# A change to a kernel

A Trainium2 kernel in raw Bass. Each change is traced through the code before it is run; then its result is given, and at the end why.

## The inputs

From the reference program:

~~~python
kernel_name = 'mk_seq_postln_d1_jaxref_r8_03d467'
~~~

The reference program's inputs, by name, type and shape:

~~~text
L0_attn_x: float32 [1, 2048, 128]
L0_attn_W_in: float32 [784, 128]
L0_attn_dt_W: float32 [16, 16]
L0_attn_dt_b: float32 [16]
L0_attn_A_log: float32 [16]
L0_attn_D_param: float32 [16]
L0_attn_W_out: float32 [128, 128]
L0_attn_norm_w: float32 [128]
L0_ffn_keys: float32 [16, 128]
L0_ffn_w1: float32 [16, 512, 128]
L0_ffn_b1: float32 [16, 512]
L0_ffn_w2: float32 [16, 128, 512]
L0_ffn_b2: float32 [16, 128]
L0_ffn_rw: float32 [16, 128]
L0_ffn_rb: float32 [16]
~~~

## The kernel

This version passes the check below. Parts that the changes do not touch are left out, as marked.

~~~python
from contextlib import ExitStack
import numpy as np
import concourse.bass as bass
from concourse import mybir
ALU = mybir.AluOpType
ACT = mybir.ActivationFunctionType
AX_X = mybir.AxisListType.X
F32 = mybir.dt.float32
BF16 = mybir.dt.bfloat16
I32 = mybir.dt.int32
U32 = mybir.dt.uint32
P = 128
D = 128
S = 2048
# ... lines 15 to 17 left out
NC = P // Q
# ... lines 19 to 24 left out
E, TOPK, F = 16, 4, 512
# ... lines 26 to 28 left out
NF, NM = S * TOPK // P, E // 2
NBLK = NF + NM
EARLY = 5
NE = (EARLY * 2 * P * TOPK - E * (P - 1)) // P + 1
# ... lines 33 to 35 left out
WB = F + FB + D
GT = 2
NG = NT // GT
ROW = D + 3 * TOPK
RA, RI, RG = D, D + TOPK, D + 2 * TOPK
SKIP = float(4 * S * TOPK)
# ... lines 42 to 89 left out
def const_table():
# ... lines 91 to 93 left out
    cols["before"] = (p < np.arange(P)[None]) * 1.0
    cols["eids"] = np.tile(np.arange(E), (P, TOPK)) * 1.0
    cols["ebase"] = np.tile(np.arange(E) * S, (P, 1)) * 1.0
    cols["tokid"] = (np.arange(NT)[None] * P + p)[:, :, None] * TOPK + np.arange(TOPK)[None, None] * 1.0
    cols["tokid"] = cols["tokid"].reshape(P, NT * TOPK)
# ... lines 99 to 118 left out
def small_table(dt_b, a_log, d_param, rb, norm_w):
    p = np.arange(P)[:, None]
    def rep(v):
        return np.broadcast_to(v[None, :], (P, v.shape[0]))
    same = (p // Q) == (np.arange(P)[None] // Q)
# ... lines 124 to 129 left out
def block_and_moe(nc, d, debug=None):
    at, _ = const_table()
    with ExitStack() as ctx:
# ... lines 133 to 177 left out
        before = sb("before", [P, P], BF16)
        ones16 = sb("ones16", [P, P], BF16)
        def ring(n, name, shape, dt=F32):
# ... lines 181 to 198 left out
        gd, ge = two("gd", [P, NC, TOPK]), two("ge", [P, NC, TOPK])
        gsum, gr = two("gsum", [P, NC]), two("gr", [P, NC])
        oh, ohs = two("oh", [P, NC, TOPK, E], BF16), two("ohs", [P, NC, TOPK, E])
        base = [sb(f"base{i}", [P, E]) for i in range(2)]
        pos = two("pos", [P, NC, E])
        sli = sb("sli", [P, NT, TOPK], I32)
# ... lines 205 to 226 left out
        sel8 = two("sel8", [P, 2, TOPK])
# ... lines 228 to 238 left out
        y4 = [group_view(w1f, 0, g, TOPK * D) for g in range(NG)]
# ... lines 240 to 245 left out
        late = bank[1]
# ... lines 247 to 257 left out
        def out_rows(q):
            return late[:, q * DE:q * DE + D]
        xrows = nc.dram_tensor("xrows", (E * S, ROW), F32, kind="Internal").ap()
        yrows = nc.dram_tensor("yrows", (S * TOPK, D), F32, kind="Internal").ap()
# ... lines 262 to 286 left out
        sent, sent2 = sems("sent", TOPK), sems("sent_late", TOPK)
# ... lines 288 to 304 left out
        def pair(stage, m_, first=0):
# ... lines 306 to 315 left out
        def _(sp):
# ... lines 317 to 327 left out
            sp.dma_start(xrows.rearrange("(e r) w -> r e w", e=E)[0:P, :, :],
                         zrow[:].unsqueeze(1).broadcast_to([P, E, ROW])).then_inc(zero_out, 16)
# ... lines 330 to 335 left out
            for k in range(TOPK):
                sp.wait_ge(sent[k], 16 * 2 * EARLY)
            def rows_in(s):
# ... lines 339 to 341 left out
                if b.peeled and b.off == NE:
                    sp.wait_ge(tab_done, 2)
                    for k in range(TOPK):
# ... lines 345 to 359 left out
            for g in range(NG):
                sp.dma_start(y4[g], yrows.rearrange("(g t p k) d -> g p t (k d)", g=NG, t=GT, k=TOPK)[g]
# ... lines 362 to 369 left out
        def _(pe):
            mm = pe.matmul
# ... lines 372 to 374 left out
            def dt_products(g):
# ... lines 376 to 378 left out
                for t in range(lo, hi):
                    if t % 4 == 0:
                        pe.wait_ge(ld[f"xT{t // 4}"], 16)
                    m = mm(bank[DT_BANKS[g]][:, t * H:(t + 1) * H], xT_all[:, t * P:(t + 1) * P], wdt[:, :], start=True, stop=True)
                m.then_inc(dtp_mm, 1)
            def decays(g):
# ... lines 385 to 393 left out
                mm(decay_sums(g)[:, 0:w], sm("decay"), dAg, start=True, stop=True)
                for k in range(2):
                    mm(chunk_totals(g, k), chunk[:, k, :], dAg, start=True, stop=True)
                for s in range(2):
                    for q in range(NC):
                        m = mm(decay_sums(g)[s * Q:(s + 1) * Q, w + q * w // 2:w + (q + 1) * w // 2].rearrange(
                            "p (m h) -> p m h", h=H), sm("decay")[:, q * Q:(q + 1) * Q], by_pair[:, :, s, :],
                            start=True, stop=True, skip_group_check=True)
                m.then_inc(dec_mm, 1)
            def key_sums(_):
                pe.wait_ge(kw_dve, 1)
                mm(bank[5][:, 16:16 + E], ones[:, :], kw[:, :], start=True, stop=True).then_inc(ksq_mm, 1)
            def z_products(g):
# ... lines 407 to 409 left out
                for k in range(g * ZG, min(g * ZG + ZG, NT)):
                    pe.wait_ge(xTp_pool, k // 4 + 1)
                    m = mm(bank[Z_BANKS[g]][:, (k - g * ZG) * D:(k - g * ZG + 1) * D], xTp[:, k, :], winT[:, 640:768],
                           start=True, stop=True)
                m.then_inc(z_mm, 1)
            def key_squares(_):
# ... lines 416 to 419 left out
                mm(bank[5][:, 16:16 + E], ones[:, :], ksq[:, :], start=True, stop=True)
                pe.wait_ge(kw_dve, 2)
                mm(bank[5][:, 32:32 + E], wonat[:, :], idkw[:, D:DE], start=True, stop=True).then_inc(ksq_mm, 1)
            def project(t):
                after(s1["b_act"], t)
                pe.wait_ge(s1["cb_act"], t + 1)
                mm(bank[0][:, 0:D], xT_all[:, t * P:(t + 1) * P], winT[:, 0:D], start=True, stop=True)
# ... lines 427 to 431 left out
            def project_cb(t):
# ... lines 433 to 436 left out
                for k, c0 in enumerate((384, 512, 128, 256)):
                    m = mm(bank[2][:, k * P:(k + 1) * P], winT[:, c0:c0 + P], xT_all[:, t * P:(t + 1) * P],
                           start=True, stop=True)
                m.then_inc(s1["cbt_mm"], 1)
            def scores(t):
# ... lines 442 to 447 left out
                for j in range(2):
                    for q in range(NC):
                        for r, b in enumerate(score_banks):
                            rows = slice(r * HR * NS, (r + 1) * HR * NS)
                            m = mm(bank[b][q * Q:(q + 1) * Q, j * P:(j + 1) * P], c_[rows, 2 + j, q * Q:(q + 1) * Q],
                                   cbd[t % 2][rows, j, q, :], start=True, stop=True, skip_group_check=True)
                m.then_inc(s1["sc_mm"], 1)
            def states(t):
                if t == 0:
                    pe.wait_ge(ts_dve, 1)
                pe.wait_ge(s1["b_act"], t + 1)
                after(s1["sm1_dve"], t)
                after(s1["ds_dve"], t // 2)
                for g in range(2 * H // 4):
                    j, r = divmod(g, 4)
                    to = states_at[r * HR * NS:(r + 1) * HR * NS, j * Q:(j + 1) * Q].rearrange("p (a s x) -> p a s x", a=2, s=2)
                    m = mm(to[:, :, t % 2, :], bs[t % 2][:, g * 32:(g + 1) * 32],
                           xz[t % 4][:, g * 32:(g + 1) * 32].rearrange("p (a x) -> p a x", a=2), start=True, stop=True, skip_group_check=True)
                m.then_inc(s1["st_mm"], 1)
            def y_cross(m_):
                if m_ == 0:
                    pe.wait_ge(fE_act, 1)
                    pe.wait_ge(fC_act, 1)
                pe.wait_ge(s1["e_act"], m_ + 1)
                pe.wait_ge(s1["cb_act"], 2 * m_ + 2)
                pe.wait_ge(s1["yit_act"], 2 * m_ + 2)
                for j in range(2):
                    for q in range(NC):
                        for s in range(2):
                            m = mm(bank[5][s * Q:(s + 1) * Q, q * D + j * 64:q * D + (j + 1) * 64],
                                   cb[(2 * m_ + s) % 4][:, j, q * Q:(q + 1) * Q], hs[m_ % 2][:, s * NC + q, j, :],
                                   start=(j == 0 and q == 0), stop=False, skip_group_check=True)
                m.then_inc(s1["yc_mm"], 1)
            def y_intra(t):
                pe.wait_ge(s1["xz_dve"], t + 1)
                if t % 2:
                    pe.wait_ge(s1["yit_act"], t)
                else:
                    after(s1["y_dve"], t // 2)
                if t == 0:
                    pe.wait_ge(kb_done, 1)
                    pe.wait_ge(wo_done0, 2)
                for a in (0, 2, 1, 3):
                    if a < 2:
                        pe.wait_ge(s1[f"sm{a}_dve"], t + 1)
                    for c_ in range(4):
                        h = 4 * a + c_
                        m = mm(turned_y[32 * c_:32 * c_ + NC * HD, a * Q:(a + 1) * Q], xz[t % 4][:, h * NC * HD:(h + 1) * NC * HD],
                               sc[t % 4][:, a % 2 * 8 + a // 2 * 2 + c_ // 2 * 4 + c_ % 2, :], start=True, stop=True, skip_group_check=True)
                m.then_inc(s1["yi_mm"], 1)
            def y_back(m_):
                pick = ident.rearrange("p (c z q w) -> p q c z w", c=4, z=2, q=NC)[:, :, :, 0, :]
                pe.wait_ge(s1["yit_act"], 2 * m_ + 2)
                for a in range(4):
                    for s in range(2):
                        y = bank[5][s * Q:(s + 1) * Q, 0:NC * D].rearrange("p (q a c w) -> p q a c w", q=NC, a=4, c=4)
                        m = mm(y[:, :, a, :, :], yiT[s][:, a * Q:(a + 1) * Q], pick, start=False, stop=(a == 3),
                               skip_group_check=True)
                m.then_inc(s1["y_mm"], 1)
            def skip_products(m_):
                if m_ == 0:
                    pe.wait_ge(wxd_done, 1)
                    pe.wait_ge(wo_done0, 2)
                for q in range(NC):
                    mm(bank[5][:, 256 + q * D:256 + (q + 1) * D], xTp[:, 2 * m_ + q, :], wxd[:, :], start=False, stop=True,
                       skip_group_check=True)
            def y_transpose(m_):
                if m_ == 0:
                    pe.wait_ge(fC_act, 3)
                    pe.wait_ge(ts_dve, 3)
                pe.wait_ge(s1["yg_dve"], m_ + 1)
                after(s1["base_dve"], m_)
                for q in range(NC):
                    m = pe.transpose(late[:, q * D:(q + 1) * D], yg[m_ % 2][:, q, :], ident)
                m.then_inc(s1["yt_mm"], 1)
            def out_product(m_):
                if m_ == 0:
                    pe.wait_ge(wo_done0, 2)
                    pe.wait_ge(ld["idn"], 16)
                pe.wait_ge(s1["yt_act"], m_ + 1)
                for q in range(NC):
                    mm(late[:, q * DE:(q + 1) * DE], xTp[:, 2 * m_ + q, :], idkw[:, :], start=True, stop=False)
                    m = mm(late[:, q * DE:(q + 1) * DE], yT[m_ % 2][:, q, :], woutn[:, :], start=False, stop=True)
                m.then_inc(s1["wo_mm"], 1)
            def positions(m_):
                if m_ == 0:
                    pe.wait_ge(bf_done, 1)
                pe.wait_ge(s1["oh_dve"], m_ + 1)
                if m_ < NP - 2:
# ... lines 537 to 552 stand in the diff
            mm(bank[5][:, 0:H], dtlow[:, 0:D], dtlow[:, D:D + H], start=True, stop=True).then_inc(wc_mm, 1)
            pe.wait_ge(wc_cp, 1)
            pe.wait_ge(ld["small"], 16)
            pe.wait_ge(ones_dve, 1)
            key_sums(0)
            dt_products(0)
            for g in range(NZ - 2):
                z_products(g)
            decays(0)
            for g in range(NZ - 2, NZ):
                z_products(g)
            project_cb(0)
            dt_products(1)
            project(0)
            project_cb(1)
            states(0)
            scores(0)
            decays(1)
            project(1)
            project_cb(2)
            decays(2)
            key_squares(0)
            states(1)
            def early_blocks():
                pe.wait_ge(c1, 13)
                mm(early_tab.rearrange("p (k b) -> p k b", k=2), ones[:, :], dg[:, 0:2, 0:NE], start=True, stop=True
                   ).then_inc(tb0_mm, 1)
            def blocks():
                pe.wait_ge(c2, LINKS_DG)
                mm(bank[5][:, 64:64 + 4 * NBP], ones[:, :], dg[:].rearrange("p k b -> p (k b)"),
                   start=True, stop=True).then_inc(tb_mm, 1)
            for s in range(1, NP):
                tile(scores, 2 * s - 2, first=2)
                pair(y_cross, s - 2, first=0)
                pair(skip_products, s - 2, first=0)
                pair(y_back, s - 2, first=0)
                tile(project_cb, 2 * s, first=4)
                tile(states, 2 * s - 1, first=3)
                tile(y_intra, 2 * s - 2)
                pair(positions, s - 3)
                tile(scores, 2 * s - 1)
                tile(project, 2 * s, first=2)
                pair(y_transpose, s - 2)
                tile(project_cb, 2 * s + 1, first=3)
                pair(out_product, s - 2)
                tile(project, 2 * s + 1, first=3)
                tile(states, 2 * s, first=2)
                tile(y_intra, 2 * s - 1)
            def rows_transpose(b):
                pe.wait_ge(got[b.slot(RB)], b.rows_got(RB))
                if b.had(1):
                    pe.wait_ge(s3["bt_act"], b.back(1).count())
                pe.transpose(turned_rows(), xb[b.slot(RB)][:, 0:D], ident).then_inc(s3["bt_mm"], 1)
            def hidden(b):
                u, w = b.slot(2), w1c[b.slot(RB)]
                pe.wait_ge(s3["bt_act"], b.count())
                pe.wait_ge(s3["w1_dve"], b.count())
                if b.had(2):
                    pe.wait_ge(s3["ht_act"], b.back(2).count())
                if b.mixed():
                    for f in range(FB):
                        for h, wh in enumerate((w, w1d[b.slot(RB)])):
                            m = mm(hidden_bank(u)[:, f * P + h * HB:f * P + (h + 1) * HB], wh[:, f * P:(f + 1) * P],
                                   xbT[u][:, h * HB:(h + 1) * HB], start=True, stop=True, skip_group_check=True)
                    m.then_inc(s3["h_mm"], 1)
                    return
                for f in range(FB):
                    m = mm(hidden_bank(u)[:, f * P:(f + 1) * P], w[:, f * P:(f + 1) * P], xbT[u][:, :], start=True, stop=True)
                m.then_inc(s3["h_mm"], 1)
            def expert_out(b):
                u = b.slot(2)
                if b.mixed():
                    ex = expert_at(mybir.EngineType.PE, b.entry(0))
                    pe.wait_ge(s3["w2_act"], b.off - NF + 1)
                    pe.wait_ge(s3["ht_act"], b.count())
                    pe.wait_ge(s3["yb_dve"], b.back(2).count())
                    for f in range(FB):
                        for h in range(2):
                            m = mm(out_bank(u)[h * HB:(h + 1) * HB, :], hT[u][:, f * P + h * HB:f * P + (h + 1) * HB],
                                   w2d[u][:, f, :] if h else w2s[:, bass.ds(ex, 1), f, :], start=(f == 0), stop=(f == FB - 1),
                                   skip_group_check=True)
# ... lines 634 to 639 left out
                for f in range(FB):
                    m = mm(out_bank(u), hT[u][:, f * P:(f + 1) * P], w2s[:, bass.ds(ex, 1), f, :],
# ... lines 642 to 691 left out
            for g in range(NG):
                mm(bank[g][:, 0:GT * D].rearrange("p (t d) -> p t d", t=GT), ident,
                   rows_all[:, g * GT:(g + 1) * GT, 0:D], start=True, stop=False)
                if g < NG - 1:
                    mm(bank[NG - 1][:, 0:GT * D].rearrange("p (t d) -> p t d", t=GT), ident,
                       rows_all[:, g * GT:(g + 1) * GT, 0:D], start=True, stop=True)
            for g in range(NG):
                pe.wait_ge(y4in[g], 16)
                for k in (2, 3):
                    mm(bank[g][:, 0:GT * D].rearrange("p (t d) -> p t d", t=GT), ident,
                       y4[g][:, :, k * D:(k + 1) * D], start=False, stop=False)
                pe.wait_ge(sf["c_fin"], g + 1)
                mm(bank[g][:, 0:GT * D].rearrange("p (t d) -> p t d", t=GT), ident, s4[g],
                   start=False, stop=True).then_inc(sf["sum_fin"], 1)
        @block.vector
        def _(ve):
# ... lines 708 to 713 left out
            def skip_weights(_):
                ve.wait_ge(ld["win"], 16)
                tt(wxd[:].rearrange("p (h w) -> p h w", h=H), winT[:, 0:D].rearrange("p (h w) -> p h w", h=H),
                   sm("D_param").unsqueeze(2).broadcast_to([P, H, HD]), ALU.mult).then_inc(wxd_done, 1)
# ... lines 718 to 735 left out
            def row_constants(_):
                ve.wait_ge(ld["cst"], 16)
                ve.tensor_copy(before[:], c("before"))
                ve.tensor_copy(ones16[:], ones[:]).then_inc(bf_done, 1)
                ve.tensor_copy(rows_all[:, :, RI:RG], c("tokid").rearrange("p (t k) -> p t k", t=NT))
            def dt_inputs(g):
# ... lines 742 to 744 left out
                tt(dtu[:, lo:hi, :], bank[DT_BANKS[g]][:, lo * H:hi * H].rearrange("p (t h) -> p t h", t=n),
                   sm("dt_b").unsqueeze(1).broadcast_to([P, n, H]), ALU.add).then_inc(dtu_dve, 1)
# ... lines 747 to 749 left out
            def dt_steps(g):
# ... lines 751 to 757 left out
                stt(out=dA[:, lo:hi, :], in0=dts[:, lo:hi, :], scalar=-1.0,
                    in1=expA[:].unsqueeze(1).broadcast_to([P, n, H]), op0=ALU.mult, op1=ALU.mult).then_inc(dA_dve, 1)
# ... lines 760 to 779 left out
            def take_x(t):
# ... lines 781 to 783 left out
                tt(xz[t % 4][:].rearrange("p (h q w) -> p q h w", h=H, q=NC),
                   by_head(bank[0][:, 0:D]).unsqueeze(1).broadcast_to([P, NC, H, HD]),
                   fBz[:, t, :, :].unsqueeze(3).broadcast_to([P, NC, H, HD]), ALU.mult).then_inc(s1["xz_dve"], 1)
# ... lines 787 to 797 left out
            def causal(t, r):
# ... lines 799 to 801 left out
                tt(sc[t % 4][:, r * HH:(r + 1) * HH, :].rearrange("p (b h) i -> p b h i", b=2),
                   two_banks.rearrange("p b (h i) -> p b h i", h=H // 4),
                   sm("causal").unsqueeze(1).unsqueeze(1).broadcast_to([P, 2, H // 4, Q]), ALU.mult).then_inc(s1[f"sm{r}_dve"], 1)
# ... lines 805 to 808 left out
            def y_scale(m_):
# ... lines 810 to 812 left out
                tt(yr[m_ % 2][:].rearrange("p q (h w) -> p q h w", h=H),
                   bank[5][:, 0:NC * D].rearrange("p (q h w) -> p q h w", q=NC, h=H),
                   fC[:, :, m_, :].unsqueeze(3).broadcast_to([P, NC, H, HD]), ALU.mult).then_inc(s1["ys_dve"], 1)
# ... lines 816 to 860 left out
            def key_bias(m_):
                ve.wait_ge(s1["xq_dve"], m_ + 1)
                tt(kbx[m_ % 2][:], kb[:].unsqueeze(1).broadcast_to([P, NC, E]),
                   xq[m_ % 2][:].unsqueeze(2).broadcast_to([P, NC, E]), ALU.add).then_inc(s1["kl_dve"], 1)
            def logits(m_):
                root_of_var(m_)
                ve.wait_ge(s1["kl_dve"], m_ + 1)
                for q in range(NC):
                    m = stt(out=lg[m_ % 2][:, q, :], in0=late[:, q * DE + D:(q + 1) * DE], scalar=rv[m_ % 2][:, q:q + 1],
# ... lines 870 to 881 left out
            def below_best(m_):
                ve.wait_ge(s1["mx_dve"], m_ + 1)
                after(s1["ge_act"], m_ - 1)
                tt(gd[m_ % 2][:], v8[m_ % 2][:, :, 0:TOPK], v8[m_ % 2][:, :, 0:1].broadcast_to([P, NC, TOPK]),
                   ALU.subtract).then_inc(s1["gd_dve"], 1)
            def one_hot(m_):
                ve.wait_ge(s1["ix_dve"], m_ + 1)
                after(s1["pos_mm"], m_ - 1)
                tt(oh[m_ % 2][:], c("eids").rearrange("p (k e) -> p k e", k=TOPK).unsqueeze(1).broadcast_to([P, NC, TOPK, E]),
                   i8[m_ % 2][:, :, 0:TOPK].unsqueeze(3).broadcast_to([P, NC, TOPK, E]), ALU.is_equal).then_inc(s1["oh_dve"], 1)
            def pack_ids(m_):
                ve.wait_ge(s1["ix_dve"], m_ + 1)
                ve.tensor_copy(rows_all[:, 2 * m_:2 * m_ + 2, RA:RI], i8[m_ % 2][:, :, 0:TOPK]).then_inc(s1["pk_dve"], 1)
            def next_base(m_):
                now = c("ebase") if m_ == 0 else base[m_ % 2][:]
                tt(base[(m_ + 1) % 2][:], late[:, 320:320 + E], now, ALU.add).then_inc(s1["base_dve"], 1)
            def place(m_):
# ... lines 899 to 901 left out
                tt(pos[m_ % 2][:], late[:, 288:288 + NC * E].rearrange("p (q e) -> p q e", q=NC),
                   now.unsqueeze(1).broadcast_to([P, NC, E]), ALU.add).then_inc(s1["pl_dve"], 1)
                next_base(m_)
            def slots(m_):
                ve.wait_ge(s1["pl_dve"], m_ + 1)
                tt(ohs[m_ % 2][:], oh[m_ % 2][:], pos[m_ % 2][:].unsqueeze(2).broadcast_to([P, NC, TOPK, E]),
# ... lines 908 to 911 left out
            def gates(m_):
# ... lines 913 to 920 left out
                tt(rows_all[:, 2 * m_:2 * m_ + 2, RG:ROW], ge[m_ % 2][:], gr[m_ % 2][:].unsqueeze(2).broadcast_to([P, NC, TOPK]),
# ... lines 922 to 1098 left out
            def picks():
# ... lines 1100 to 1102 left out
                mark(tt(cnn[:], eeq[:].unsqueeze(1).broadcast_to([P, 2, E]), own[:], ALU.mult))
# ... lines 1104 to 1149 left out
            def ids(b):
# ... lines 1151 to 1156 left out
                stt(out=sel8[u][:], in0=x[:, RA:RI].unsqueeze(1).broadcast_to([P, 2, TOPK]), scalar=eid,
# ... lines 1158 to 1315 left out
        def _(ac):
# ... lines 1317 to 1390 left out
            def yT_copy(m_):
                ac.wait_ge(s1["yt_mm"], m_ + 1)
                after(s1["wo_mm"], m_ - 1)
                act(yT[m_ % 2][:].rearrange("p q d -> p (q d)"), late[:, 0:NC * D], cp).then_inc(s1["yt_act"], 1)
# ... lines 1395 to 1411 left out
            def ids_packed(m_):
                ac.wait_ge(s1["ix_dve"], m_ + 1)
                act(rows_all[:, 2 * m_:2 * m_ + 2, RA:RI], i8[m_ % 2][:, :, 0:TOPK], cp).then_inc(s1["pk_act"], 1)
# ... lines 1415 to 1568 left out
        def _(po):
# ... lines 1570 to 1580 left out
            def send_one(m_, i):
                g, k = 2 * m_ + i // TOPK, i % TOPK
# ... lines 1583 to 1600 left out
            def send(m_):
                ready(m_)
                for i in range(2 * TOPK):
# ... lines 1604 to 1616 left out
            def chunk_factors(g):
# ... lines 1618 to 1621 left out
                po.tensor_tensor(of_chunks, of_chunks, sm("head16").unsqueeze(1).broadcast_to([P, k1 - k0, H]),
# ... lines 1623 to 1632 left out
                for mm_ in range(m0, m1):
                    m = po.tensor_copy(gmx[:, mm_, :].rearrange("p (a w c) -> p a w c", a=4, w=HD),
                                       gm[:, mm_, :, :].rearrange("p c a -> p a c").unsqueeze(2).broadcast_to([P, 4, HD, CP + 1]))
# ... lines 1636 to 1640 left out
            def give(b):
                r = b.slot(RB)
                wait_apart(po, [(s3["yw_act"], b.count()), (s3["id_dve"], b.count())], zero_out, 16)
                po.indirect_dma_start(out=yrows, out_offset=bass.IndirectOffsetOnAxis(ap=idi[r][:, 0:1], axis=0),
                                      in_=yw[r][:, :], in_offset=None, bounds_check=S * TOPK - 1,
                                      oob_is_err=False).then_inc(put[r], 16)
            def last_root():
                po.wait_ge(var_dve, 1)
                po.tensor_tensor(rv[(NP - 1) % 2][:], lnv[(NP - 1) % 2][:], c("mhalf").broadcast_to([P, NC]), ALU.pow
                                 ).then_inc(rv_pool, 1)
            def last_gates():
# ... lines 1652 to 1654 left out
                po.tensor_tensor(ge[m_ % 2][:].rearrange("p q k -> p (q k)"), c("euler").broadcast_to([P, NC * TOPK]),
# ... lines 1656 to 1659 left out
            for i in range(2 * TOPK):
# ... lines 1661 to 1666 left out
            for i in range(2 * TOPK):
# ... lines 1668 to 1702 left out
~~~

## The check

Each version is built for the chip and then run in the instruction-level simulator with its race detector on. The run must end, and the outputs must be finite and agree with the reference within bounds. A version can fail by a data race, a semaphore race, a deadlock, NaN or inf, wrong values, a read of memory that it has not written, or a refusal by the build. The simulator fills memory that was never written with NaN and refuses most reads of bytes that still belong to an earlier tile. The race detector takes semaphore waits and drains, with what follows from them, as order. Queue order serves between TensorE's matmuls and transposes, except in the row-tile case below; on another engine it does not order a compute instruction's write after an earlier compute instruction's read, whatever the distance. It also counts as data races, when nothing orders them, two engines on one PSUM bank and 32-partition quadrant, reads included; two matmuls from different row tiles of one tiling mode into one bank and quadrant; and two Pool instructions in which different Q7 cores both read or both write the same 16 partitions, the cores being counted from each operand's start partition. A wait on an engine's compute instruction covers its earlier compute instructions. Most reads of SBUF or PSUM bytes last written under another tensor's name are refused, padding included.

## Change 1, to the kernel above

~~~diff
--- before.py
+++ after.py
@@ -537,16 +537,18 @@
                     pe.wait_ge(s1["x2_act"], m_ + 1)
                 else:
                     pe.wait_ge(s1["x2_dve"], m_ - NP + 3)
-                for q in range(NC):
-                    for k in range(TOPK):
-                        mm(late[:, 288 + q * E:288 + (q + 1) * E], before[:, :], oh[m_ % 2][:, q, k, :], start=(k == 0),
-                           stop=(q == 0 and k == TOPK - 1))
+                both = oh[m_ % 2]
                 for k in range(TOPK):
-                    mm(late[:, 288 + E:288 + 2 * E], ones16[:, :], oh[m_ % 2][:, 0, k, :], start=False, stop=(k == TOPK - 1))
-                for q in range(NC):
-                    for k in range(TOPK):
-                        m = mm(late[:, 320:320 + E], ones16[:, :], oh[m_ % 2][:, q, k, :], start=(q == 0 and k == 0),
-                               stop=(q == 1 and k == TOPK - 1))
+                    mm(late[:, 288 + E:288 + 3 * E].rearrange("p (c e) -> p c e", c=2), ones16[:, :],
+                       both[:, 0:1, k, :].broadcast_to([P, 2, E]), start=(k == 0), stop=False, skip_group_check=True)
+                mm(late[:, 288:288 + E], before[:, :], both[:, 0, 0, :], start=True, stop=False, skip_group_check=True)
+                mm(late[:, 288 + E:288 + 2 * E], before[:, :], both[:, 1, 0, :], start=False, stop=False, skip_group_check=True)
+                for k in range(1, TOPK):
+                    mm(late[:, 288:288 + 2 * E].rearrange("p (q e) -> p q e", q=NC), before[:, :], both[:, :, k, :], start=False,
+                       stop=(k == TOPK - 1), skip_group_check=True)
+                for k in range(TOPK):
+                    m = mm(late[:, 320:320 + E], ones16[:, :], both[:, 1, k, :], start=False, stop=(k == TOPK - 1),
+                           skip_group_check=True)
                 m.then_inc(s1["pos_mm"], 1)
             pe.wait_ge(turn_set, 1)
             pe.wait_ge(ld["dtlow"], 16)
~~~

### Trace

1. The diff is one hunk, inside `positions(m_)` on TensorE.
   - The old per-`q` loop of `before` matmuls into `late[:, 288:320]` goes.
   - The old `ones16` loop into `late[:, 304:320]` and the old `ones16` loop over both `q` into `late[:, 320:336]` go.
   - Four new `ones16` matmuls write a [P, 2, E] output at `late[:, 304:336]`, moving operand `both[:, 0:1, k, :]` broadcast to two copies.
   - Two single `before` matmuls follow, for k = 0: one into 288:304 with `start=True`, one into 304:320 with `start=False`.
   - Three `before` matmuls for k = 1..3 write 288:320 with both chunks moving.
   - Four `ones16` matmuls add `both[:, 1, k, :]` into 320:336. The last one still carries `pos_mm`.
   - All are in PSUM bank 1 (`late = bank[1]`). No semaphore is added or removed.

2. Shapes. E = 16, so `288 + E` = 304 and `288 + 3 * E` = 336. That is 32 columns, rearranged to [P, 2, 16]. `oh` is [P, NC, TOPK, E] in bf16. `both[:, 0:1, k, :]` is [P, 1, 16], broadcast to [P, 2, 16], and a zero step on a moving read is only a repeated read. `both[:, :, k, :]` is [P, NC, 16]. NC is 2: `late[:, 320:...]` follows two chunk slices. 288:320 rearranged with q=NC gives [P, 2, 16]. The partitions are full and the output lies in SBUF's counterpart for TensorE, PSUM, at fp32. Column 336 × 4 = 1344 bytes, inside the 2 KiB bank. The operands are legal.

3. Count of products against the old code. The old code gives:
   - 288:304 = before·oh[0];
   - 304:320 = before·oh[1] + ones·oh[0];
   - 320:336 = ones·oh[0] + ones·oh[1].

   The new code issues 4 `ones16` into 304:336 (ones·oh[0] for both), then `before` with k = 0 for each chunk, then k = 1..3 for both, then ones·oh[1] into 320:336. As a sum of terms the sets are equal. Whether they really add depends on the start flags.

4. Ordering with other engines. `positions` still waits on `oh_dve` for m_+1 and on `x2_act` or `x2_dve` before the first write. The readers `place` and `next_base` read 288:320 and 320:336, and `pos_mm` still rises once on the last matmul. TensorE matmuls complete in program order, so that increment covers all 13 matmuls. `one_hot` waits `after(s1["pos_mm"], m_ - 1)` before rewriting `oh`, and all of TensorE's reads of `oh` precede the increment. This closes without a race. All stationary operands use the full 128 partitions, so no differing row tiles meet.

5. Do the two `start=True` matmuls disturb each other? The Trainium skill, on PSUM, states that a matmul with the first flag clears the written bits of the whole 2 KiB bank over the quadrants it writes, not only its own columns, while the data stays. A later matmul without the flag overwrites where the bit is clear. Walk for m_ = 0:
   - `ones16`, k = 0, `start=(k == 0)`: bank 1 bits cleared, 304:336 written, bits set on 304:336.
   - `ones16`, k = 1, 2, 3: added. 304:320 and 320:336 each hold N0[e], the count of picks of expert e in chunk 0.
   - `mm(late[:, 288:288 + E], before[:, :], both[:, 0, 0, :], start=True, ...)`: this clears the bits of all of bank 1, so 304:336 keep their data N0 with bits clear. Bits are now set only on 288:304.

6. Continuing. `mm(late[:, 288 + E:288 + 2 * E], before[:, :], both[:, 1, 0, :], start=False, ...)`: the bits at 304:320 are clear, so it overwrites. N0 is gone from the chunk 1 columns. k = 1..3 then add `before` terms to both blocks with the bits set. The final 288:304 is right. The final 304:320 is before·oh[1] only, without N0.

7. Then `mm(late[:, 320:320 + E], ones16[:, :], both[:, 1, k, :], start=False, ...)`. At k = 0 the bits of 320:336 are still clear, so it overwrites N0. k = 1..3 add. The final total is N1, not N0 + N1. `skip_group_check=True` turns off the group check, and the skill says no error is raised on the chip. The old code did not meet this: each of its groups was finished before the next `start=True`, and the cleared bits were never needed again.

8. Does every trip suffer? The flags do not depend on m_. For m_ = 0, a middle m_ = 4, and the last pair the same thirteen matmuls run with the same flags. `next_base` adds the wrong total: after m pairs `base` holds the sum of chunk 1 counts only, about half the true value. S * TOPK = 8192 picks in all; the base ends near 4096 summed over experts.

9. Effect on positions. In one pair, chunk 0 tokens take base + before·oh[0] and chunk 1 tokens take base + before·oh[1], with the same base. The first pick of an expert in chunk 0 and its first pick in chunk 1 get one slot. So rows of `xrows` collide wherever both chunks pick an expert, which 512 picks per chunk over 16 experts guarantees in practice. One row of each colliding pair is lost, on each of the pairs.

10. Effect on `yrows`. `give` scatters expert outputs to rows taken from `idi`, built from the ids carried in `xrows`. A lost row means its (token, k) row of `yrows` is never scattered. The printed zeroing touches `xrows` rows 0:P only, and no printed line fills `yrows`. At the end `sp.dma_start(y4[g], yrows.rearrange(...)[g]` loads every row, and the closing matmuls sum them. Memory never written is NaN, so the load of `y4` meets NaN.

11. Could another failure come earlier? The early tables assume NE = (5·2·128·4 − 16·127)//128 + 1 = 25 full blocks after EARLY pairs, but the count is now about 2560 rows, so fewer exist. That too may bring a failure. Colliding indirect writes could be reported as a DRAM race if the detector resolves actual rows; the code of `send_one` and `rows_in` is partly left out, so this stays open. The waits themselves are on fixed counts, so nothing printed blocks.

12. Weighing. The certain fault is the `start=True` on 288:304 that clears the bits of 304:336 while their sums are still open. It makes slots collide on every schedule. Lost picks leave `yrows` rows unwritten, so NaN is the likeliest report. Plain wrong values come next if those rows happen to be filled in left-out lines, then a race on `xrows` rows. The forecast is failure by NaN.

Verdict before the run: it produces NaN or inf (chance of passing: 3 in 100).

### Result

The version failed with a data race.

~~~text
RaceCondition: Single-core race (core 0)
WRITE(xrows) without proper synchronization with prior op WRITE(xrows) that updates sent2 to 16, but this WRITE only waited on sent2 >= 0. Both are SDMA packets (numbered per (queue, engine) ring, over the whole run, in the order their producers registered them): prior is packet #2 on SWDGE queue 0 (qPoolDynamic) engine 0; current is packet #4 on SWDGE queue 0 (qPoolDynamic) engine 0: same ring (engine 0), but no packet from #2 up to (not including) #4 carries DMB or WB, and a bit on the later packet itself orders nothing before it. Remedy: DMB or WB on the earlier packet (or one between them) [cut]
Prior Instruction I-8308 :  PL DMACopy out=[dt.float32@xrows_set:[[140, 32768], [1, 140]]] in=[dt.float32@rows_all_set:[[2240, 128], [1, 140]], dt.int32@sli_set+2:[[64, 128], [1, 1]], R[Pool_last_index_8306]] queue=qPoolDynamic mode=Copy oob_is_err=True cce_op=AluOpType.bypass single_packet=False ant_dge_precooked=False  update:S[sent2]+=16
Current Instruction I-8316 :  PL DMACopy out=[dt.float32@xrows_set:[[140, 32768], [1, 140]]] in=[dt.float32@rows_all_set+140:[[2240, 128], [1, 140]], dt.int32@sli_set+4:[[64, 128], [1, 1]], R[Pool_last_index_8314]] queue=qPoolDynamic mode=Copy oob_is_err=True cce_op=AluOpType.bypass single_packet=False ant_dge_precooked=False  update:S[sent0]+=16
~~~

## Trying a fix

Steps 5 to 9 found this, and step 11 left the race open. Prior I-8308 sends chunk 0 (`sli_set+2`, `sent2`); current I-8316 sends chunk 1 (`sli_set+4`, `rows_all_set+140`, `sent0`). Both write `xrows`. Only the second `start=True` must go. The message is cut.

~~~diff
--- before.py
+++ after.py
@@ -542,5 +542,5 @@
                     mm(late[:, 288 + E:288 + 3 * E].rearrange("p (c e) -> p c e", c=2), ones16[:, :],
                        both[:, 0:1, k, :].broadcast_to([P, 2, E]), start=(k == 0), stop=False, skip_group_check=True)
-                mm(late[:, 288:288 + E], before[:, :], both[:, 0, 0, :], start=True, stop=False, skip_group_check=True)
+                mm(late[:, 288:288 + E], before[:, :], both[:, 0, 0, :], start=False, stop=False, skip_group_check=True)
                 mm(late[:, 288 + E:288 + 2 * E], before[:, :], both[:, 1, 0, :], start=False, stop=False, skip_group_check=True)
                 for k in range(1, TOPK):
~~~

The first `ones16` matmul clears the bits of bank 1, so `before` with k = 0 still overwrites 288:304, while 304:320 and 320:336 keep the chunk 0 counts and add their later terms. The slots become distinct again. The new reliance is on clear bits at 288:304; no matmul comes between, and `y_cross` uses the same idiom. Counts, waits and space are unchanged. A pass is likely, unless a hidden group rule objects. Chance of passing: 95 in 100.

The patched version passed the check.

The run confirms that dropping the second `start=True` ends the fault in the simulator; neither version was run on a chip. It cures it, adding no order and giving up nothing of the change. The forecast's "no matmul comes between" is false: the `ones16` products with k = 1..3 stand between the clear and the `before` product. They write only 304:336, so the bits of 288:304 stay clear. No other printed place needs mending.

## Why change 1 failed

The deciding rule is the Trainium skill's, on PSUM: a matmul with the first flag clears the written bits of its whole bank over the quadrants it writes, and leaves the data. Distinct rows protected the scatters before the change, since even within one ring a write is not ordered after an earlier write. A chip would be harmed: such a clear gives wrong numbers there without an error, and the scatters to one row stay unordered there too.

The trace in hindsight. Steps 5 to 9 reached the cause, including the colliding `xrows` rows. Step 12 went wrong in its ranking: it put NaN first and "a race on `xrows` rows" last. Step 11 had left open whether the detector resolves actual rows. The printed code already leaned towards the race, although the code of `send_one` is partly left out: `sems("sent", TOPK)` suggests one semaphore per k, and `g, k = 2 * m_ + i // TOPK, i % TOPK` puts both tiles of a pair in one run of scatters. The collision arises in pair 0, long before `y4` is loaded or summed.

The failing run stopped at the race, so it did not test the NaN chain of step 10. That chain also assumed that left-out lines do not fill `yrows`. Step 7's second loss, in 320:336, is real, but pair 0's collision does not need it; the patched version has neither loss.

Step 2's phrase "SBUF's counterpart for TensorE, PSUM" is loose: the output is simply in PSUM. Step 10 misstates the zeroing: with `"(e r) w -> r e w"` and `[0:P, :, :]` it covers the first P rows of every expert's region, not rows 0:P of `xrows` only. Step 8 leaves out that `base` also holds `ebase`: its figure of 4096 is for the counts alone.

To carry over. When matmuls of several column groups in one PSUM bank and the same quadrants are reordered, follow the written bits through each `start=True`, and place none where another sum there has been begun and is still to be added to. If the damaged values are scatter indices, ask first whether the scatters whose rows now coincide are ordered.
